# A change to a kernel

A Trainium2 kernel in Tile. Each change is traced through the code before it is run; then its result is given, and at the end why.

## The kernel

This version passes the check below. Parts that the changes do not touch are left out, as marked.

~~~python
from contextlib import ExitStack
import concourse.bass as bass
import concourse.tile as tile
from concourse import mybir
from concourse._compat import with_exitstack
from concourse.expressions import smin
from concourse.masks import make_identity
F32 = mybir.dt.float32
I32 = mybir.dt.int32
U32 = mybir.dt.uint32
AF = mybir.ActivationFunctionType
ALU = mybir.AluOpType
# ... lines 13 to 19 stand in the diff
EXTRA = SLOTS - FIRST
QUAD = 4
ZERO = 1024
NG = EXTRA // QUAD
XT = 6
LEAD = 4
# ... lines 26 to 28 left out
def after(tc, ins, others, kind, why):
    dep = mybir.DependencyInfo(kind, mybir.DependencyReason.DATA)
    for o in others:
        tc.add_manual_dep(ins.ins, o.ins.name, dep, reason=why)
class Scatters:
    def __init__(self, tc, key):
        self.tc, self.key, self.all, self.ended = tc, key, [], None
    def add(self, ins):
        tc = self.tc
        keep = [o.ins for o in self.all[:1]]
        tc.declare_no_dep(ins.ins, group=self.key, keep=keep, reason="distinct rows")
        tc.add_to_no_dep_group(self.key, ins.ins)
        if self.all:
            after(tc, ins, self.all[:1], mybir.DependencyClass.NoSync, "behind the first scatter")
        self.all.append(ins)
# ... lines 44 to 73 left out
):
    nc = tc.nc
    B, N, D = x.shape
    NT = N // P
    DH = D // P
    HN = 512
    NV = N // HN
    HT = HN // P
    const = ctx.enter_context(tc.tile_pool(name="const", bufs=1))
    dram = ctx.enter_context(tc.tile_pool(name="dram", bufs=1, space=bass.MemoryType.DRAM))
    small = ctx.enter_context(tc.tile_pool(name="small", bufs=4))
    psum = []
    def bank():
        return psum[-1].tile([P, HN], F32, tag="bank", name="bank")
    def psum_pool(stack, name, bufs):
        psum.append(stack.enter_context(tc.tile_pool(name=name, bufs=bufs, space=bass.MemoryType.PSUM)))
        return psum[-1]
    recent = []
# ... lines 92 to 103 left out
    adj_sb = const.tile([P, NT, N], F32, name="adj_sb")
    adj_v = adj.rearrange("(t p) v -> p t v", p=P)
    def load_first_weights(pool, queue):
        w = pool.tile([P, DH, 3, D], F32, name="w1")
# ... lines 108 to 110 left out
        wm = pool.tile([P, DH, D], F32, name="wm")
# ... lines 112 to 114 left out
    ident = const.tile([P, P], F32, name="ident")
    make_identity(nc, ident)
    def column(a, name):
        t = const.tile([P, DH], F32, name=name)
        nc.sync.dma_start(t, a.rearrange("(h p) -> p h", p=P))
        return t
    def everywhere(a, n, name):
        t = const.tile([P, n], F32, name=name)
        nc.sync.dma_start(t, bcast_rows(a, n))
        return t
    beta2 = everywhere(g0_beta2, 1, "beta2")
    beta3 = everywhere(g0_beta3, 1, "beta3")
    b1r = everywhere(g0_b1, D, "b1r")
    def transpose_weight(dst, src):
        ps = bank()
        for dh in range(DH):
            for eh in range(DH):
# ... lines 132 to 159 stand in the diff
    hT_d = dram.tile([GB, P, DH * N], F32, name="hT_d")
    NGR = B // GB
    u_d = [dram.tile([N, GB * D], F32, name=f"u{g}_d") for g in range(NGR)]
    v_d = [dram.tile([N, GB * D], F32, name=f"v{g}_d") for g in range(NGR)]
    DUMP = N * N
    SPARE = DUMP + XT * QUAD * P
    dense = [dram.tile([SPARE + N * SLOTS, GB], F32, name=f"dense{i}_d") for i in range(BUFS)]
    TABLE = NG * NT * P
    WORDS = 16
    extra_d = dram.tile([2 * TABLE, WORDS], F32, name="extra_d")
    slot_v = const.tile([P, NT, SLOTS], U32, name="slot_v")
    slot_a = const.tile([P, NT, SLOTS], F32, name="slot_a")
    slot_at = const.tile([P, NT, SLOTS], U32, name="slot_at")
    x_node = const.tile([P, XT, 1 + QUAD], U32, name="x_node")
    x_at = const.tile([P, XT, QUAD], U32, name="x_at")
    x_a = const.tile([P, XT, QUAD], F32, name="x_a")
# ... lines 176 to 184 stand in the diff
    def load_kept(pools, b):
        h = load_h(pools[0], b)
        hT = node_pairs(pools[0].tile([P, DH * N], F32, tag="wide", name="hT"))
        nc.sync.dma_start(hT.rearrange("p h n -> p (h n)"), hT_d[b])
        return h, hT
    def turned(pool, h):
        hT = node_pairs(pool.tile([P, DH * N], F32, tag="wide", name="hT"))
        for v in range(NV):
            for dh in range(DH):
                ps = bank()
                for c in range(HT):
                    t = v * HT + c
# ... lines 197 to 205 stand in the diff
        yield 2.4
        for t0 in range(0, NT, 2):
            st = st_pool.tile([P, 2, 3, D], F32, tag="st", name="st")
            for c in range(2):
                t = t0 + c
                ps, ps2 = bank(), bank()
                for dh in range(DH):
                    product(
                        ps, hT[:, dh, t * P : (t + 1) * P], w1[:, dh, :2, :].rearrange("p s k -> p (s k)"),
                        start=dh == 0, stop=dh == DH - 1,
                    )
                for dh in range(DH):
                    product(
                        ps2[:, :D], hT[:, dh, t * P : (t + 1) * P], w1[:, dh, 2, :],
                        start=dh == 0, stop=dh == DH - 1,
                    )
                nc.vector.tensor_tensor(st[:, c, 0, :], ps[:, :D], b1r, ALU.add)
                nc.scalar.activation(st[:, c, 1, :], ps[:, D:], AF.Copy)
                nc.scalar.activation(st[:, c, 2, :], ps2[:, :D], AF.Copy)
                yield 2.6
            ts = slice(t0, t0 + 2)
            for side, d in ((0, u_d[g]), (1, v_d[g])):
                view = d.rearrange("(t p) (c k) -> p t c k", p=P, c=GB)
# ... lines 229 to 235 stand in the diff
                cols = slice(v * HN, (v + 1) * HN)
                ps = bank()
                for ut in range(NT):
                    product(
                        ps, h[:, ut, dh * P : (dh + 1) * P], adj_sb[:, ut, cols],
                        start=ut == 0, stop=ut == NT - 1,
                    )
                nc.vector.tensor_tensor(mT[:, dh, cols], ps, hT[:, dh, cols], ALU.mult)
                yield 6.9
        zb = node_pairs(pools[1].tile([P, DH * N], F32, tag="wide", name="zb"))
        for v in range(NV):
            cols = slice(v * HN, (v + 1) * HN)
            for eh in range(DH):
                ps = bank()
                for dh in range(DH):
                    product(
                        ps, wm[:, dh, eh * P : (eh + 1) * P], mT[:, dh, cols], start=dh == 0, stop=dh == DH - 1,
                    )
                nc.vector.scalar_tensor_tensor(zb[:, eh, cols], hT[:, eh, cols], beta1, ps, ALU.mult, ALU.add)
            yield 3.4
        nc.sync.dma_start(zb_d[b], zb.rearrange("p h n -> p (h n)"))
    NF = NG * NT
    to_u = const.tile([P, NF], U32, name="to_u")
# ... lines 259 to 274 stand in the diff
        nc.gpsimd.memset(ones, 1.0)
        below = prep1.tile([P, P], F32, name="below")
        nc.gpsimd.affine_select(
            out=below, in_=ones, pattern=[[1, P]], compare_op=ALU.is_gt, fill=0.0, base=0, channel_multiplier=-1,
        )
        spare_row = prep1.tile([P, NF], F32, name="spare_row")
        nc.gpsimd.iota(
            spare_row, pattern=[[P, NF]], base=TABLE, channel_multiplier=1, allow_small_or_imprecise_dtypes=True
# ... lines 283 to 285 left out
        nc.gpsimd.iota(
            empty[:, :, 1 + 2 * QUAD : 1 + 3 * QUAD], pattern=[[QUAD * P, XT], [P, QUAD]], base=DUMP,
            channel_multiplier=1, allow_small_or_imprecise_dtypes=True,
        )
        nc.sync.dma_start(extra_d[: XT * P].rearrange("(i p) w -> p i w", p=P), empty)
        w2r = everywhere(g0_W2.rearrange("d o -> (d o)"), D, "w2r")
        b1c = column(g0_b1, "b1c")
        w2c = column(g0_W2.rearrange("d o -> (d o)"), "w2c")
        bac = column(g0_ba, "bac")
        bmc = column(g0_bm, "bmc")
        l1b = column(g1_b, "l1b")
        b2s = everywhere(g0_b2, 1, "b2s")
        beta1 = everywhere(g0_beta1, 1, "beta1")
# ... lines 299 to 326 stand in the diff
            left = prep.tile([P, N], F32, tag="left", name="left")
            nc.vector.tensor_scalar(left, row, 0.0, 0.0, ALU.not_equal, ALU.add, accum_out=there[:, t : t + 1])
            src = row
            for r in range(SLOTS // 8):
                s = slice(8 * r, 8 * r + 8)
                nc.vector.max(out=slot_a[:, t, s], in_=src)
                if r < SLOTS // 8 - 1:
                    nc.vector.match_replace(
# ... lines 335 to 341 stand in the diff
        full = prep1.tile([P, NG, NT], F32, name="full")
        for q in range(NG):
            nc.vector.tensor_scalar(full[:, q, :], slot_a[:, :, FIRST + QUAD * q], 0.0, None, ALU.is_gt)
        flags = full.rearrange("p g t -> p (g t)")
        ps = bank()
        nc.tensor.matmul(ps[:, :NF], below, flags, start=True, stop=True)
        ps2 = bank()
        nc.tensor.matmul(ps2[:, :NF], ones, flags, start=True, stop=True)
        held = prep1.tile([P, NT, SLOTS], F32, name="held")
        nc.vector.tensor_scalar(held, slot_a, 0.0, None, ALU.is_gt)
        counts = prep1.tile([P, 4], F32, name="counts")
        nc.vector.tensor_reduce(counts[:, 0:1], held, AX.XY, ALU.add)
        nc.vector.tensor_reduce(counts[:, 1:2], there, AX.X, ALU.add)
# ... lines 355 to 369 left out
        while step < NF:
            nxt = prep1.tile([P, NF], F32, name=f"run{step}")
            nc.vector.tensor_copy(nxt[:, :step], run[:, :step])
            nc.vector.tensor_tensor(nxt[:, step:], run[:, step:], run[:, : NF - step], ALU.add)
# ... lines 374 to 376 left out
        nc.vector.tensor_scalar(fits, run[:, NF - 1 : NF], float(XT * P), None, ALU.is_le)
        ok = const.tile([P, 1], I32, name="ok")
        nc.vector.scalar_tensor_tensor(ok, ps3[:, :1], 0.0, fits, ALU.is_equal, ALU.mult)
        to = prep1.tile([P, NF], F32, name="to")
        nc.vector.tensor_tensor(to, run, total, ALU.subtract)
        nc.vector.tensor_tensor(to, to, ps[:, :NF], ALU.add)
        nc.vector.tensor_tensor(to, to, spare_row, ALU.subtract)
        nc.vector.tensor_tensor(to, to, flags, ALU.mult)
        nc.vector.tensor_tensor(to_u, to, spare_row, ALU.add)
        more(1000)
# ... lines 387 to 395 stand in the diff
    def layers(pools, b, edge_sums, h, hT, w1, wm):
        wide, row, part = pools
        def wtile(name):
            return wide.tile([P, DH * N], F32, tag="wide", name=name)
        def feat_major(name):
            return wtile(name).rearrange("p (h n) -> p h n", h=DH)
        def node_major(name):
            return wtile(name).rearrange("p (t d) -> p t d", t=NT)
        mT = feat_major("mT")
        for dh in range(DH):
            for v in range(NV):
                cols = slice(v * HN, (v + 1) * HN)
                ps = bank()
# ... lines 409 to 415 left out
        for dh in range(DH):
# ... lines 417 to 420 left out
        for v in range(NV):
            cols = slice(v * HN, (v + 1) * HN)
# ... lines 423 to 433 left out
        for jt in range(NT):
# ... lines 435 to 444 left out
        for v in range(NV):
            cols = slice(v * HN, (v + 1) * HN)
            sums = [bank() for _ in range(DH)]
            for jt in range(NT):
                a = part.tile([P, HN], F32, tag="part", name="adjT_in")
                nc.sync.dma_start(a, adjT_d[jt][:, cols])
                for eh in range(DH):
                    nc.tensor.matmul(
                        sums[eh], y[:, jt, eh * P : (eh + 1) * P], a, start=jt == 0, stop=jt == NT - 1,
                    )
                if jt % 4 == 3:
                    yield
            for eh in range(DH):
                nc.scalar.activation(x1T[:, eh, cols], sums[eh], AF.Relu, bias=l1b[:, eh : eh + 1])
# ... lines 459 to 465 stand in the diff
                for dh in range(DH):
                    nc.tensor.matmul(
                        ps, rows[:, dh, :], xT[:, dh, v * HN : (v + 1) * HN],
                        start=dh == 0, stop=dh == DH - 1,
                    )
                nc.vector.tensor_scalar(frow[:, v * HN : (v + 1) * HN], ps, b2, None, ALU.add)
            fcol = small.tile([P, NT], F32, name="fcol")
            feats = node_major("feats")
            for jt in range(NT):
                ps = bank()
                for dh in range(DH):
                    nc.tensor.matmul(
                        ps[:, : D + 1], xT[:, dh, jt * P : (jt + 1) * P], wT[:, dh, :],
# ... lines 479 to 485 left out
            for v in range(NV):
                cols = slice(v * HN, (v + 1) * HN)
                eT = [wtile("eT").rearrange("p (t n) -> p t n", n=HN) for _ in range(2)]
                total = small.tile([P, HT], F32, name="total")
                for c in range(HT):
                    it = v * HT + c
# ... lines 492 to 533 left out
        def store(v, o):
            back = wtile("back").rearrange("p (t d) -> p t d", d=D)
            for c in range(HT):
                it = v * HT + c
# ... lines 538 to 545 left out
    with tc.If(listed > 0) as arm:
        with ExitStack() as stack:
            zs = stack.enter_context(tc.tile_pool(name="zs", bufs=2))
            slot_pool = stack.enter_context(tc.tile_pool(name="slots", bufs=LEAD + 2))
            wide_z = stack.enter_context(tc.tile_pool(name="wide_z", bufs=4))
            wide_t = stack.enter_context(tc.tile_pool(name="wide_t", bufs=5))
            acc_psum = stack.enter_context(tc.tile_pool(name="acc", bufs=4, space=bass.MemoryType.PSUM))
            psum_pool(stack, "banks", 4)
            gd_pool = stack.enter_context(tc.tile_pool(name="gd", bufs=4))
            gc_pool = stack.enter_context(tc.tile_pool(name="gc", bufs=2))
            put = [Scatters(tc, f"scores {g}") for g in range(NGR)]
            finished = []
            TW = NT * (D + 1)
            def acc_bank():
                return acc_psum.tile([P, HN], F32, tag="acc", name="acc")
# ... lines 561 to 564 left out
            def scatter(dst, at, src):
                return nc.gpsimd.indirect_dma_start(
                    out=dst[:], out_offset=bass.IndirectOffsetOnAxis(ap=at, axis=0), in_=src, in_offset=None,
                )
            def score_steps(pool):
                W = GB * D
                todo = [
                    (g, t, k) for g in range(NGR) for t in range(NT + XT) for k in range(FIRST if t < NT else QUAD)
# ... lines 573 to 578 stand in the diff
                )
                spare = pool.tile([P, NT, SLOTS], F32, name="spare")
                nc.gpsimd.iota(
                    spare, pattern=[[P * SLOTS, NT], [1, SLOTS]], base=SPARE, channel_multiplier=SLOTS,
                    allow_small_or_imprecise_dtypes=True,
                )
                held = pool.tile([P, NT, SLOTS], F32, name="held")
                where = pool.tile([P, NT, SLOTS], F32, name="where")
                for part in (slice(0, FIRST), slice(FIRST, SLOTS)):
                    for t in range(NT):
                        for lo in range(part.start, part.stop, 8):
                            sl = slice(lo, lo + 8)
                            nc.vector.max_index(slot_v[:, t, sl], slot_a[:, t, sl], adj_sb[:, t, :])
# ... lines 592 to 602 left out
                    nc.vector.tensor_tensor(slot_at[:, :, part], at, spare[:, :, part], ALU.add)
                    yield
                def to_extra_rows():
                    rows = pool.tile([P, NG, NT, WORDS], F32, name="xrows")
                    nc.gpsimd.memset(rows, 0.0)
                    for q in range(NG):
                        sl = slice(FIRST + QUAD * q, FIRST + QUAD * (q + 1))
                        nc.vector.tensor_copy(rows[:, q, :, 0], node)
                        nc.vector.tensor_copy(rows[:, q, :, 1 : 1 + QUAD], slot_v[:, :, sl])
                        nc.vector.tensor_copy(rows[:, q, :, 1 + QUAD : 1 + 2 * QUAD], slot_a[:, :, sl])
                        nc.vector.tensor_copy(rows[:, q, :, 1 + 2 * QUAD : 1 + 3 * QUAD], slot_at[:, :, sl])
                    moved = Scatters(tc, "extra rows")
# ... lines 615 to 629 stand in the diff
                    for _ in range(2 if len(waiting) > 4 else 1):
# ... lines 631 to 636 stand in the diff
                        ss[t] = small.tile([P, FIRST, GB], F32, tag="s", name="s")
                    s = ss[t]
                    add = nc.vector.tensor_tensor(z, z, u, ALU.add)
                    after(tc, add, recent[:1], mybir.DependencyClass.Sync, "keeps pace")
                    zk = z.rearrange("p (c k) -> p c k", k=D)
                    nc.vector.scalar_tensor_tensor(
                        zk, zk, 0.0, w2r[:, None, :].to_broadcast([P, GB, D]), ALU.max, ALU.mult
                    )
                    for c in range(GB):
                        nc.scalar.activation(zk[:, c, :], zk[:, c, :], AF.Copy, accum_out=s[:, k, c : c + 1])
                    if n == 8:
                        moved = to_extra_rows()
                    if k == slots - 1:
                        sv = s[:, :slots, :].rearrange("p s c -> p (s c)")
                        nc.scalar.activation(sv, sv, AF.Exp, bias=nb2, scale=-1.0)
                        nc.vector.tensor_scalar(sv, sv, 1.0, None, ALU.add)
                        nc.vector.reciprocal(sv, sv)
                        gt = small.tile([P, FIRST, GB], F32, tag="g", name="gt")
                        nc.vector.tensor_tensor(
                            gt[:, :slots, :], s[:, :slots, :],
                            av[:, :slots].unsqueeze(2).to_broadcast([P, slots, GB]), ALU.mult,
                        )
                        for j in range(slots):
                            waiting.append((put[g], dense[g % BUFS], at[:, j : j + 1], gt[:, j, :]))
                        if t == NT + XT - 1:
                            for group, *what in waiting:
# ... lines 663 to 671 stand in the diff
                    return FIRST, slot_v[:, t, :], slot_at[:, t, :], slot_a[:, t, :]
                return QUAD, x_node[:, t - NT, 1:], x_at[:, t - NT, :], x_a[:, t - NT, :]
            def fetch(us, zt, g, t, k):
                if k == 0:
                    u = us[g, t] = zs.tile([P, GB * D], F32, tag="u", name="u")
                    if t < NT:
                        nc.sync.dma_start(u, u_d[g][t * P : (t + 1) * P, :])
                    else:
                        gather(u, u_d[g], x_node[:, t - NT, 0:1])
                z = zt[g, t, k] = slot_pool.tile([P, GB * D], F32, tag="z", name="z")
                gather(z, v_d[g], lists(t)[1][:, k : k + 1])
            class Side:
                def __init__(self, steps):
                    self.steps, self.owed = steps, 0.0
                def along(self, main, rate):
                    for us in main:
                        self.owed += us * rate
# ... lines 689 to 694 stand in the diff
                side = Side(score_steps(own1))
# ... lines 696 to 737 stand in the diff
                    tops = small.tile([P, NV], F32, tag="tops", name="tops")
                    sh = small.tile([P, 4], F32, tag="shift", name="shift")
                    banks = []
                    for v in range(NV):
                        ps = bank()
                        for dh in range(DH):
                            product(
                                ps, rows[:, dh, :], xs[i][:, dh, v * HN : (v + 1) * HN],
# ... lines 746 to 748 left out
                        banks.append(ps)
# ... lines 750 to 752 left out
                    nc.vector.scalar_tensor_tensor(sh[:, 3:4], b2, 2.0, sh[:, 0:1], ALU.mult, ALU.add)
                    for v in range(NV):
                        nc.vector.tensor_scalar(
                            r[:, v * HN : (v + 1) * HN], banks[v], sh[:, 3:4], 0.0, ALU.add, ALU.max
                        )
                    nc.scalar.activation(r, r, AF.Exp, scale=-0.99)
                    rho.append(r)
                    shift.append(sh)
                    yield 3.4
                for i in range(2):
# ... lines 763 to 769 stand in the diff
                                start=dh == 0, stop=dh == DH - 1,
                            )
                        q = f[:, jt, D : D + 1]
                        nc.scalar.activation(q, ps[:, D : D + 1], AF.Exp, bias=shift[i][:, 1:2], scale=0.01)
                        nc.scalar.activation(
                            ta[:, jt : jt + 1], ps[:, D : D + 1], AF.Exp, bias=shift[i][:, 2:3], scale=0.99
                        )
                        if jt % 2:
                            nc.scalar.activation(f[:, jt, :D], ps[:, :D], AF.Identity, scale=q)
                        else:
                            nc.vector.tensor_scalar(f[:, jt, :D], ps[:, :D], q, None, ALU.mult)
                        yield 0.86
                    feats.append(f)
                    tau.append(ta)
                for i in range(2):
                    for v in range(NV):
# ... lines 786 to 792 stand in the diff
                            for c in range(HT):
                                product(
                                    acc[c][:, : D + 1], m[:, c * P : (c + 1) * P], feats[i][:, jt, :],
                                    start=jt == 0, stop=jt == NT - 1,
                                )
                            yield 1.7
                        share = small.tile([P, HT], F32, tag="share", name="share")
                        for c in range(HT):
                            nc.vector.reciprocal(share[:, c : c + 1], acc[c][:, D : D + 1])
                        finish(i, v, acc, share)
                        yield 1.2
            def with_edges(g, hw, z):
                view = dense[g % BUFS][:DUMP].rearrange("(t p v) b -> t p v b", p=P, v=N)
                QN = HN // 2
                for v in range(N // QN):
                    cols = slice(v * QN, (v + 1) * QN)
                    acc = [[acc_bank(), bank()] for _ in range(GB)]
                    for ut in range(NT):
                        gd = gd_pool.tile([P, QN, GB], F32, tag="gd", name="gd")
                        put[g].before(nc.sync.dma_start(gd, view[ut][:, cols, :]))
                        gc = gc_pool.tile([P, GB, QN], F32, tag="gc", name="gc")
# ... lines 814 to 827 left out
            def pair_layers(b, z, ahead):
                y = [node_major("y") for _ in range(2)]
                for jt in range(0, NT, 2):
                    for i in range(2):
# ... lines 832 to 838 left out
                        evacuate(y[i][:, jt : jt + 2, :], ps.rearrange("p (t d) -> p t d", t=2))
                        yield 1.7
                for v in range(NV):
                    cols = slice(v * HN, (v + 1) * HN)
                    acc = [[acc_bank() for _ in range(DH)] for _ in range(2)]
                    for jt in range(NT):
                        a = three.tile([P, HN], F32, tag="a", name="adjT_in")
                        nc.sync.dma_start(a, adjT_d[jt][:, cols])
                        for i in range(2):
                            for eh in range(DH):
                                product(
                                    acc[i][eh], y[i][:, jt, eh * P : (eh + 1) * P], a,
                                    start=jt == 0, stop=jt == NT - 1,
                                )
# ... lines 853 to 872 stand in the diff
                biased = [False, False]
                def third(i, v, acc, share):
                    if not biased[i]:
# ... lines 876 to 882 stand in the diff
                        it = v * HT + c
                        for k in range(2):
                            for dh in range(DH):
                                nc.tensor.transpose(
# ... lines 887 to 907 stand in the diff
                    next(side.steps)
                side.along(with_edges(g, hw, z), RATE[1])
                side.along(pair_layers(g * GB, z[:2], lambda: None), RATE[1])
                side.along(pair_layers(g * GB + 2, z[2:], lambda: ahead(g + 1)), RATE[1])
            assert next(side.steps, "end") == "end"
            psum.pop()
    with arm.Else():
        with ExitStack() as stack:
            wide = stack.enter_context(tc.tile_pool(name="dwide", bufs=9))
            row = stack.enter_context(tc.tile_pool(name="drow", bufs=6))
            hid_pool = stack.enter_context(tc.tile_pool(name="dhid", bufs=8))
            part = stack.enter_context(tc.tile_pool(name="dpart", bufs=4))
            own = stack.enter_context(tc.tile_pool(name="dstrip", bufs=1))
# ... lines 921 to 926 stand in the diff
            nc.vector.memset(strip, 0.0)
            for kh in range(DH):
                nc.vector.tensor_copy(strip[:, kh, Q - 1 : Q], w2c[:, kh : kh + 1])
            def every_pair(hT):
                preU = wide.tile([P, DH * N], F32, tag="wide", name="preU").rearrange("p (h n) -> p h n", h=DH)
                preV = wide.tile([P, DH * N], F32, tag="wide", name="preV").rearrange("p (h n) -> p h n", h=DH)
                for kh in range(DH):
                    for v in range(NV):
                        cols = slice(v * HN, (v + 1) * HN)
                        for side, dst in ((0, preU), (1, preV)):
                            ps = bank()
                            for dh in range(DH):
                                nc.tensor.matmul(
                                    ps, w1[:, dh, side, kh * P : (kh + 1) * P], hT[:, dh, cols],
# ... lines 941 to 990 left out
            with tc.For_i(0, B, 1) as b:
                h = load_h(wide, b)
                hT = turned(wide, h)
# ... lines 994 to 1004 left out
def kernel(**inputs):
# ... lines 1006 to 1012 left out
    for name in _INS:
        a = _np.ascontiguousarray(inputs[name])
        arrays[f"in_{name}_dram"] = a
        args.append(nc.dram_tensor(f"in_{name}_dram", a.shape, _mybir.dt.from_np(a.dtype), kind="ExternalInput").ap())
    shape = tuple(_np.shape(inputs["x"]))
    args.append(nc.dram_tensor("out_0_dram", shape, F32, kind="ExternalOutput").ap())
# ... lines 1019 to 1022 left out
~~~

## The check

Each version is built for the chip and then run in the instruction-level simulator with its race detector on. The run must end, and the outputs must be finite and agree with the reference within bounds. A version can fail by a data race, a semaphore race, a deadlock, NaN or inf, wrong values, a read of memory that it has not written, or a refusal by the build. The simulator fills memory that was never written with NaN and refuses most reads of bytes that still belong to an earlier tile. Tile gives a tile its slot at its first write; tiles of one tag take their slots in the order in which the code first writes them, while other ready work may be reordered; a deadlock over slots is found when the kernel is built.

## Change 1, to the kernel above

~~~diff
--- before.py
+++ after.py
@@ -13,7 +13,7 @@
 AX = mybir.AxisListType
 P = 128
 GB = 4
-BUFS = 3
+BUFS = 2
 RATE = (0.28, 0.235)
 SLOTS = 32
 FIRST = 16
@@ -132,28 +132,46 @@
                 at = (dh * DH + eh) * P
                 nc.tensor.transpose(ps[:, at : at + P], src[:, eh, dh * P : (dh + 1) * P], ident)
         nc.scalar.activation(dst, ps.rearrange("p (h d) -> p h d", h=DH), AF.Copy)
-    def gat_weights(prep, W1, W2, b2, bias2, name):
-        nat = load_natural(prep, W1)
-        w2 = column(W2, f"{name}_w2")
-        wT = const.tile([P, DH, D + 1], F32, name=f"{name}_wT")
-        transpose_weight(wT[:, :, :D], nat)
-        ps = bank()
-        for dh in range(DH):
-            for oh in range(DH):
-                nc.tensor.matmul(
-                    ps[:, dh : dh + 1], nat[:, oh, dh * P : (dh + 1) * P], w2[:, oh : oh + 1],
-                    start=oh == 0, stop=oh == DH - 1,
-                )
-        nc.vector.tensor_copy(wT[:, :, D], ps[:, :DH])
-        rows = const.tile([P, DH, P], F32, name=f"{name}_rows")
-        for dh in range(DH):
-            nc.vector.tensor_copy(rows[:, dh, :], wT[:, dh, D : D + 1].to_broadcast([P, P]))
-        b2 = everywhere(b2, 1, f"{name}_b2")
-        return wT, rows, b2, column(bias2, f"{name}_bias2c")
-    def load_natural(prep, a):
-        t = prep.tile([P, DH, D], F32, tag="nat", name="nat")
-        nc.scalar.dma_start(t, a.rearrange("(c p) k -> p c k", p=P))
+    class Attention:
+        def __init__(self, W1, W2, b2, bias2, name):
+            self.W1 = W1
+            self.w2 = column(W2, f"{name}_w2")
+            self.b2 = everywhere(b2, 1, f"{name}_b2")
+            self.bias2 = column(bias2, f"{name}_bias2c")
+            self.wT = const.tile([P, DH, D + 1], F32, name=f"{name}_wT")
+            self.rows = const.tile([P, DH, P], F32, name=f"{name}_rows")
+        def prepare(self, stage):
+            nat = load_natural(stage, self.W1)
+            transpose_weight(self.wT[:, :, :D], nat)
+            ps = bank()
+            for dh in range(DH):
+                for oh in range(DH):
+                    nc.tensor.matmul(
+                        ps[:, dh : dh + 1], nat[:, oh, dh * P : (dh + 1) * P], self.w2[:, oh : oh + 1],
+                        start=oh == 0, stop=oh == DH - 1,
+                    )
+            nc.vector.tensor_copy(self.wT[:, :, D], ps[:, :DH])
+            for dh in range(DH):
+                nc.vector.tensor_copy(self.rows[:, dh, :], self.wT[:, dh, D : D + 1].to_broadcast([P, P]))
+    def load_natural(stage, a):
+        t = stage(DH * D).rearrange("p (c k) -> p c k", c=DH)
+        nc.sync.dma_start(t, a.rearrange("(c p) k -> p c k", p=P))
         return t
+    def prepare(stage):
+        transpose_weight(l1wT, load_natural(stage, g1_W))
+        for gat in (gat2, gat3):
+            gat.prepare(stage)
+        yield 1
+        for jt in range(NT):
+            st = stage(N)
+            for v in range(NV):
+                ps = bank()
+                for c in range(HT):
+                    it = v * HT + c
+                    nc.tensor.transpose(ps[:, c * P : (c + 1) * P], adj_sb[:, it, jt * P : (jt + 1) * P], ident)
+                nc.scalar.activation(st[:, v * HN : (v + 1) * HN], ps, AF.Copy)
+            nc.sync.dma_start(adjT_d[jt], st)
+            yield 1.2
     adjT_d = dram.tile([NT, P, N], F32, name="adjT_d")
     zb_d = dram.tile([B, P, DH * N], F32, name="zb_d")
     hw_d = dram.tile([B, P, NT * D], F32, name="hw_d")
@@ -176,9 +194,11 @@
     def zero_pieces(i):
         flat = dense[i][:DUMP].rearrange("(c p r) b -> c p (r b)", p=P, r=ZERO // GB)
         return [flat[c] for c in range(flat.shape[0])]
-    def load_h(pool, b, tag="wide"):
-        h = pool.tile([P, NT, D], F32, tag=tag, name="h")
-        nc.sync.dma_start(h, x[b].rearrange("(t p) d -> p t d", p=P))
+    def load_h(pool, b, pieces=1):
+        h = pool.tile([P, NT, D], F32, tag="wide", name="h")
+        n = NT // pieces
+        for t in range(0, NT, n):
+            nc.sync.dma_start(h[:, t : t + n, :], x[b, t * P : (t + n) * P].rearrange("(t p) d -> p t d", p=P))
         return h
     def node_pairs(t):
         return t.rearrange("p (h n) -> p h n", h=DH)
@@ -197,9 +217,8 @@
                     nc.tensor.transpose(ps[:, c * P : (c + 1) * P], h[:, t, dh * P : (dh + 1) * P], ident)
                 evacuate(hT[:, dh, v * HN : (v + 1) * HN], ps)
         return hT
-    def edge_sides(pools, st_pool, b, w1, keep=False):
+    def edge_sides(pools, st_pool, b, w1, h, keep=False):
         g, bl = divmod(b, GB)
-        h = load_h(pools[0], b)
         hT = turned(pools[0], h)
         if keep:
             nc.sync.dma_start(hT_d[bl], hT.rearrange("p h n -> p (h n)"))
@@ -229,7 +248,7 @@
                 nc.sync.dma_start(view[:, ts, bl, :], st[:, :, side, :])
             nc.sync.dma_start(hw_d[b].rearrange("p (t d) -> p t d", t=NT)[:, ts, :], st[:, :, 2, :])
         return h, hT
-    def without_edges(pools, b, h, hT, wm):
+    def without_edges(pools, b, h, hT, wm, bank):
         mT = node_pairs(pools[1].tile([P, DH * N], F32, tag="wide", name="mT"))
         for dh in range(DH):
             for v in range(NV):
@@ -259,16 +278,17 @@
     with ExitStack() as stack:
         prep = stack.enter_context(tc.tile_pool(name="prep", bufs=3))
         prep1 = stack.enter_context(tc.tile_pool(name="prep1", bufs=1))
-        early = stack.enter_context(tc.tile_pool(name="early", bufs=6))
+        early = stack.enter_context(tc.tile_pool(name="early", bufs=8))
         psum_pool(stack, "psum", 8)
         w1, wm = load_first_weights(prep1, nc.scalar)
         def first_group():
             for b in range(GB):
-                yield from edge_sides((early, early), prep, b, w1, keep=True)
-        work = [first_group()]
-        next(work[0])
+                yield from edge_sides((early, early), prep, b, w1, hs[b], keep=True)
+        hs = [load_h(early, b, pieces=1 if b else 4) for b in range(2)]
         for t in range(NT):
             nc.sync.dma_start(adj_sb[:, t, :], adj_v[:, t, :])
+        hs += [load_h(early, b) for b in range(2, GB)]
+        work = first_group()
         zero = prep1.tile([P, ZERO], F32, name="zero")
         nc.gpsimd.memset(zero, 0.0)
         ones = prep1.tile([P, P], F32, name="ones")
@@ -299,28 +319,17 @@
         nb2 = const.tile([P, 1], F32, name="nb2")
         zbias = const.tile([P, DH], F32, name="zbias")
         l1wT = const.tile([P, DH, D], F32, name="l1wT")
-        def transposed_adj():
-            for jt in range(NT):
-                st = prep.tile([P, N], F32, tag="adjT", name="adjT")
-                for v in range(NV):
-                    ps = bank()
-                    for c in range(HT):
-                        it = v * HT + c
-                        nc.tensor.transpose(ps[:, c * P : (c + 1) * P], adj_sb[:, it, jt * P : (jt + 1) * P], ident)
-                    nc.scalar.activation(st[:, v * HN : (v + 1) * HN], ps, AF.Copy)
-                nc.sync.dma_start(adjT_d[jt], st)
-                yield 1.2
-        work.append(transposed_adj())
+        gat2 = Attention(g2_W1, g2_W2, g2_b2, g2_bias2, "g2")
+        gat3 = Attention(g3_W1, g3_W2, g3_b2, g3_bias2, "g3")
         zeros = [p for i in range(BUFS) for p in zero_pieces(i)]
         def clear():
             if zeros:
                 after(
-                    tc, nc.sync.dma_start(zeros.pop(0), zero), recent[:1], mybir.DependencyClass.Sync, "keeps pace"
+                    tc, nc.scalar.dma_start(zeros.pop(0), zero), recent[:1], mybir.DependencyClass.Sync, "keeps pace"
                 )
         def more(n):
             for _ in range(n):
-                while work and next(work[0], "end") == "end":
-                    work.pop(0)
+                next(work, None)
         there = prep1.tile([P, NT], F32, name="there")
         for t in range(NT):
             row = adj_sb[:, t, :]
@@ -335,7 +344,7 @@
                         out=left, in_to_replace=slot_a[:, t, s], in_values=src, imm_value=-1.0
                     )
                     src = left
-            more(3)
+            more(4)
             if t > 2:
                 clear()
                 clear()
@@ -387,9 +396,6 @@
         nc.vector.tensor_scalar(nb2, b2s, -1.0, None, ALU.mult)
         nc.vector.tensor_scalar(zbias, bac, beta2, None, ALU.mult)
         nc.vector.scalar_tensor_tensor(zbias, bmc, beta3, zbias, ALU.mult, ALU.add)
-        transpose_weight(l1wT, load_natural(prep, g1_W))
-        gat2 = gat_weights(prep, g2_W1, g2_W2, g2_b2, g2_bias2, "g2")
-        gat3 = gat_weights(prep, g3_W1, g3_W2, g3_b2, g3_bias2, "g3")
         psum.pop()
     listed = nc.values_load(ok[0:1, 0:1], min_val=0, max_val=1)
     by_scalar[0] = False
@@ -459,7 +465,7 @@
                 nc.vector.tensor_tensor(x1T[:, eh, cols], x1T[:, eh, cols], zT[:, eh, cols], ALU.add)
             yield
         def gat(xT, weights, name, emit):
-            wT, rows, b2, bias2 = weights
+            wT, rows, b2, bias2 = weights.wT, weights.rows, weights.b2, weights.bias2
             frow = row.tile([P, N], F32, tag="row", name="frow")
             for v in range(NV):
                 ps = bank()
@@ -573,6 +579,7 @@
                 ]
                 us, zt, ss = {}, {}, {}
                 waiting = []
+                moving = []
                 node = pool.tile([P, NT], F32, name="node")
                 nc.gpsimd.iota(
                     node, pattern=[[P, NT]], base=0, channel_multiplier=1, allow_small_or_imprecise_dtypes=True
@@ -615,15 +622,18 @@
                     for q in range(NG):
                         for t in range(NT):
                             k = q * NT + t
-                            waiting.append((moved, extra_d, to_u[:, k : k + 1], rows[:, q, t, :]))
+                            moving.append((moved, extra_d, to_u[:, k : k + 1], rows[:, q, t, :]))
                     return moved
                 def from_extra_rows(moved):
                     got = pool.tile([P, XT, WORDS], F32, name="got")
                     moved.before(nc.sync.dma_start(got, extra_d[: XT * P].rearrange("(i p) w -> p i w", p=P)))
-                    nc.vector.tensor_copy(x_node, got[:, :, : 1 + QUAD])
+                    after(
+                        tc, nc.vector.tensor_copy(x_node, got[:, :, : 1 + QUAD]), recent[:1],
+                        mybir.DependencyClass.Sync, "keeps pace",
+                    )
                     nc.vector.tensor_copy(x_a, got[:, :, 1 + QUAD : 1 + 2 * QUAD])
                     nc.vector.tensor_copy(x_at, got[:, :, 1 + 2 * QUAD : 1 + 3 * QUAD])
-                moved = None
+                moved, arrive = None, 0
                 for n, (g, t, k) in enumerate(todo):
                     if n + LEAD < len(todo):
                         fetch(us, zt, *todo[n + LEAD])
@@ -631,6 +641,10 @@
                         if waiting:
                             group, *what = waiting.pop(0)
                             group.add(scatter(*what))
+                    if moving:
+                        group, *what = moving.pop(0)
+                        group.add(scatter(*what))
+                        arrive = n + 16
                     slots, _, at, av = lists(t)
                     z, u = zt.pop((g, t, k)), us[g, t]
                     if k == 0:
@@ -663,9 +677,8 @@
                                 group.add(scatter(*what))
                             waiting.clear()
                             finished.append(g)
-                    if moved and len(moved.all) == NF:
+                    if moved and not moving and n == arrive:
                         from_extra_rows(moved)
-                        moved = None
                     yield
             def lists(t):
                 if t < NT:
@@ -689,6 +702,20 @@
                         while self.owed >= 1:
                             self.owed -= 1
                             next(self.steps, None)
+            def ttile(name):
+                return wide_t.tile([P, TW], F32, tag="wide", name=name)
+            def node_major(name):
+                return ttile(name)[:, : NT * D].rearrange("p (t d) -> p t d", t=NT)
+            first_hw = []
+            def load_hw(b):
+                hw = node_major("hw")
+                nc.sync.dma_start(hw, hw_d[b].rearrange("p (t d) -> p t d", t=NT))
+                return hw
+            def load_z(g):
+                z = [node_pairs(wide_z.tile([P, DH * N], F32, tag="wide", name="z")) for _ in range(GB)]
+                for i in range(GB):
+                    nc.sync.dma_start(z[i], node_pairs(zb_d[g * GB + i]))
+                return z
             with ExitStack() as first:
                 own1 = first.enter_context(tc.tile_pool(name="own1", bufs=1))
                 st_pool = first.enter_context(tc.tile_pool(name="st", bufs=2))
@@ -696,42 +723,38 @@
                 w1, wm = load_first_weights(own1, nc.sync)
                 zero = own1.tile([P, ZERO], F32, name="zero")
                 nc.gpsimd.memset(zero, 0.0)
+                def stage(n):
+                    return st_pool.tile([P, 2 * 3 * D], F32, tag="st", name="stage")[:, :n]
                 def score_free():
                     pools = (wide_t, wide_z)
+                    kept = [load_kept(pools, 0)]
+                    yield from prepare(stage)
                     for b in range(B):
                         if b < GB:
-                            h, hT = load_kept(pools, b)
+                            h, hT = kept.pop() if kept else load_kept(pools, b)
                         else:
-                            h, hT = yield from edge_sides(pools, st_pool, b, w1)
-                        yield from without_edges(pools, b, h, hT, wm)
+                            h, hT = yield from edge_sides(pools, st_pool, b, w1, load_h(pools[0], b))
+                        if b == B - 1:
+                            first_hw.extend(load_hw(i) for i in range(GB - 1))
+                        yield from without_edges(pools, b, h, hT, wm, acc_bank)
                 def with_zeros(main):
                     for n, us in enumerate(main):
-                        if n < 24 or n % 2:
+                        if n < 24 or n % 3 == 0:
                             clear()
                         yield us
                 side.along(with_zeros(score_free()), RATE[0])
                 assert not zeros
             two = stack.enter_context(tc.tile_pool(name="two", bufs=2))
             three = stack.enter_context(tc.tile_pool(name="three", bufs=3))
+            four = stack.enter_context(tc.tile_pool(name="four", bufs=4))
             ea = adj_sb
-            nc.sync.dma_start(ea, adjT_d.rearrange("t p n -> p t n"))
+            first_hw.append(load_hw(GB - 1))
+            loaded = [(first_hw, load_z(0))]
             for jt in range(NT):
+                nc.sync.dma_start(ea[:, jt, :], adjT_d[jt])
                 nc.scalar.activation(ea[:, jt, :], ea[:, jt, :], AF.Exp)
-            def ttile(name):
-                return wide_t.tile([P, TW], F32, tag="wide", name=name)
-            def node_major(name):
-                return ttile(name)[:, : NT * D].rearrange("p (t d) -> p t d", t=NT)
-            def load_group(g):
-                hw, z = [], []
-                for i in range(GB):
-                    hw.append(node_major("hw"))
-                    nc.sync.dma_start(hw[i], hw_d[g * GB + i].rearrange("p (t d) -> p t d", t=NT))
-                for i in range(GB):
-                    z.append(node_pairs(wide_z.tile([P, TW], F32, tag="wide", name="z")[:, : DH * N]))
-                    nc.sync.dma_start(z[i], node_pairs(zb_d[g * GB + i]))
-                return hw, z
             def attention(xs, weights, finish):
-                wT, rows, b2, bias2 = weights
+                wT, rows, b2 = weights.wT, weights.rows, weights.b2
                 rho, feats, tau, shift = [], [], [], []
                 for i in range(2):
                     r = two.tile([P, N], F32, tag="rho", name="rho")
@@ -763,7 +786,7 @@
                     f = ttile("feats").rearrange("p (t d) -> p t d", t=NT)
                     ta = small.tile([P, NT], F32, tag="tau", name="tau")
                     for jt in range(NT):
-                        ps = bank()
+                        ps = bank() if jt % 2 else acc_bank()
                         for dh in range(DH):
                             product(
                                 ps[:, : D + 1], xs[i][:, dh, jt * P : (jt + 1) * P], wT[:, dh, :],
@@ -786,7 +809,7 @@
                         cols = slice(v * HN, (v + 1) * HN)
                         acc = [acc_bank() for _ in range(HT)]
                         for jt in range(NT):
-                            m = three.tile([P, HN], F32, tag="m", name="m")
+                            m = four.tile([P, HN], F32, tag="m", name="m")
                             nc.vector.scalar_tensor_tensor(
                                 m, rho[i][:, cols], tau[i][:, jt : jt + 1], ea[:, jt, cols], ALU.max, ALU.mult
                             )
@@ -853,20 +876,20 @@
                         yield 3.4
                     for i in range(2):
                         for eh in range(DH):
-                            r = two.tile([P, HN], F32, tag="r", name="r")
+                            r = four.tile([P, HN], F32, tag="m", name="r")
                             nc.scalar.activation(r, acc[i][eh], AF.Relu, bias=l1b[:, eh : eh + 1])
                             nc.vector.tensor_tensor(z[i][:, eh, cols], z[i][:, eh, cols], r, ALU.add)
                 def second(i, v, acc, share):
                     cols = slice(v * HN, (v + 1) * HN)
                     ps = [bank() for _ in range(DH)]
                     for c in range(HT):
-                        val = two.tile([P, D], F32, tag="val", name="val")
+                        val = four.tile([P, 2, D], F32, tag="st", name="val")[:, 0, :]
                         nc.scalar.activation(val, acc[c][:, :D], AF.Identity, scale=share[:, c : c + 1])
                         for dh in range(DH):
                             nc.tensor.transpose(ps[dh][:, c * P : (c + 1) * P], val[:, dh * P : (dh + 1) * P], ident)
                     for dh in range(DH):
                         nc.vector.scalar_tensor_tensor(
-                            z[i][:, dh, cols], ps[dh], gat2[3][:, dh : dh + 1], z[i][:, dh, cols], ALU.add, ALU.add
+                            z[i][:, dh, cols], ps[dh], gat2.bias2[:, dh : dh + 1], z[i][:, dh, cols], ALU.add, ALU.add
                         )
                 yield from attention(z, gat2, second)
                 ahead()
@@ -876,7 +899,7 @@
                         biased[i] = True
                         for dh in range(DH):
                             nc.scalar.activation(
-                                z[i][:, dh, :], z[i][:, dh, :], AF.Identity, bias=gat3[3][:, dh : dh + 1]
+                                z[i][:, dh, :], z[i][:, dh, :], AF.Identity, bias=gat3.bias2[:, dh : dh + 1]
                             )
                     for c in range(0, HT, 2):
                         ps = bank()
@@ -887,21 +910,20 @@
                                     ps[:, k * D + dh * P : k * D + (dh + 1) * P],
                                     z[i][:, dh, (it + k) * P : (it + k + 1) * P], ident,
                                 )
-                        st = two.tile([P, 2, D], F32, tag="st", name="st")
+                        st = four.tile([P, 2, D], F32, tag="st", name="st")
                         for k in range(2):
                             nc.scalar.activation(
                                 st[:, k, :], acc[c + k][:, :D], AF.Identity, scale=share[:, c + k : c + k + 1]
                             )
                         both = st.rearrange("p t d -> p (t d)")
                         nc.vector.tensor_tensor(both, both, ps, ALU.add)
-                        nc.sync.dma_start(
+                        nc.scalar.dma_start(
                             out[b + i, it * P : (it + 2) * P].rearrange("(t p) d -> p t d", p=P), st
                         )
                 yield from attention(z, gat3, third)
-            loaded = [load_group(0)]
             def ahead(g):
                 if g < NGR:
-                    loaded.append(load_group(g))
+                    loaded.append(([load_hw(g * GB + i) for i in range(GB)], load_z(g)))
             for g in range(NGR):
                 hw, z = loaded.pop(0)
                 while g not in finished:
@@ -921,6 +943,8 @@
             psum_s = stack.enter_context(tc.tile_pool(name="dpsum_s", bufs=1, space=bass.MemoryType.PSUM))
             psum_pool(stack, "dpsum", 6)
             w1, wm = load_first_weights(own, nc.scalar)
+            for _ in prepare(lambda n: wide.tile([P, DH * N], F32, tag="wide", name="stage")[:, :n]):
+                pass
             Q = 32
             NQ = P // Q
             strip = own.tile([P, DH, 2 * Q - 1], F32, name="strip")
~~~

### Trace

1. The hunks in order.
 - `BUFS` 3 → 2: DRAM tiles `dense`, the list `zeros`, the index `g % BUFS`.
 - `gat_weights` → class `Attention` plus `prepare(stage)`: const tiles `wT`, `rows`, `l1wT`, DRAM `adjT_d`, tag "bank".
 - `load_h` gains `pieces` and loses `tag`; `edge_sides` takes `h`; `without_edges` takes `bank`.
 - `early` 6 → 8, `hs` preloaded, `work` is one generator, `more(4)`, `clear` on the scalar queue.
 - Transposed adjacency and weight work leave prep.
 - `layers` reads attributes of `weights`.
 - `moving` and `arrive` split the extra-row scatters from `waiting`.
 - `load_hw`, `load_z` and `first_hw` replace `load_group`; `with_zeros` uses `n % 3`; pool `four` carries "m" and "st".
 - `feats` alternates PSUM pools; output stores go to the scalar queue; the Else arm drains `prepare`.

2. Sizes. The constants and shapes fit N = 1024, D = 256, NT = 8, DH = 2, NV = 2, HT = 4. B is not printed. The old assertion `assert not zeros` bounds it: three tables of 4M floats in pieces of 128 × 1024 give 96 clears. Prep does two for t = 3..7, so 10. The old main had 6 yields for b < 4 and 15 afterwards. B = 8 gives 84 yields and 24 + 30 + 10 = 64 clears, too few; B = 12 gives 94. B = 16 gives 204 yields and 124. Barring hidden clears, B is at least 16; B = 16 and NGR = 4 are taken below.

3. Does the new clear rate still empty `zeros`? There are 64 pieces, of which 10 go in prep. `prepare` yields 1 + 8 = 9, so main has 213 yields: 24 clears for n < 24, then 63 multiples of three. 87 is at least 54, and the assertion holds.

4. Could a clear be traced after a scatter into the same table, wiping scores? Table 0 needs 22 clears in main, n = 0..21. New main time before the last of them is 10.6 + 2 × 34.4 = 79.4, plus 6.9 for n = 21 itself; at 0.28 that is about 24 side steps. Formerly 22 clears spanned about 120 µs, or 33 steps. Group 0's first scatter needs k = 15 and the setup yields. The old order had more side steps behind the same clears. Table 1's last clear falls near n = 111, about 450 µs or 126 steps; group 1's first scatter comes after step 152 + 16. Table 1 is ordered; in table 0 the last clears write the rows of the last nodes, not those of t = 0, which are scattered first.

5. Does group 2 overwrite table 0 before `with_edges(0)` is traced? A group has 8 × 16 + 6 × 4 = 152 steps. Score-free main is 10.6 + 16 × 34.4 + 12 × 23.2 = 839 µs, or 235 steps. `with_edges(0)` adds perhaps 26 (its yields are left out). About 261 is far below 304 + 16, where group 2 first scatters. Later groups take roughly 455 µs of pair work plus the edges, about 132 steps. `with_edges(1)` ends near 393, below group 3's 456 + 16. Two tables suffice, and the same cells are rewritten because the adjacency is shared.

6. Is that reuse synchronised? In `Scatters.add` only group-mates are declared free. The first scatter keeps its dependencies on readers of the old table, and later ones are queued behind it by the NoSync edge on GpSimd. A wait on the first holds the issue of the rest. Here the readers are traced earlier, so the WAR edge exists.

7. The extra rows. `to_extra_rows` runs at n = 8, after that trip's pop. Pops happen at n = 9..40, 32 entries = NF. `arrive` becomes 56, and `from_extra_rows(moved)` fires once at n = 56 with `moving` empty. The load passes through `moved.before`. The first use of `x_node` is the fetch at n = 124, so it is written in time. At n = 0 `moved` is None, so `arrive = 0` does nothing. `rows` and `got` sit in own1, finished long before that scope closes.

8. Who writes `l1wT`, `wT`, `rows` and `adjT_d`? In the If arm `score_free` runs `yield from prepare(stage)` before the b loop; readers come in `pair_layers` and the `ea` load. In the Else arm the `for _ in prepare(...)` loop drains it before `tc.For_i`. Both arms are covered. `stage(N)` is 1024 of 1536 floats, `stage(DH * D)` is 512; the Else stage is 2048 wide. Transposes write 512 fp32, one bank.

9. Is `adj_sb` still natural when transposed? `ea[:, jt, :]` is loaded only after all of `score_free`, so the transposes and `max_index` are traced first. The reload reads `adjT_d[jt]`, written by the DMA in `prepare`. Tracked edges cover both.

10. Slots in prep: four `h` and four `hT` fit `early` = 8. `hs` is bound before the generator first runs, and `next(work, None)` tolerates the end. With `pieces=4`, n = 2 and t = 0, 2, 4, 6 cover all rows.

11. Slots in `wide_t` (5): at b = 15, h and hT plus three hw make five. `load_hw(3)` comes after `without_edges`, whose reads release h. `load_z(0)` takes four `wide_z` slots once mT and zb drain. No cycle here. In `ahead`, four hw precede two `feats`, which counts six against five; the old text called `load_group` at the same point with the same order. The printed lines do not explain how that count is met, but the change adds no tile to it.

12. PSUM: acc 4 + banks 4 = 8. `without_edges` takes acc while no other acc is live. `feats` takes acc on even jt, before `acc = [acc_bank() ...]` of the sums and after earlier ones are read. Each is released by its ScalarE or VectorE reads.

13. Space. Prep adds 2 × 8 KiB in `early` and drops 3 × (4 + 2) KiB of "adjT" and "nat". Late pools were two (4+2+1+2) × 2 = 18 plus three 12 = 30 KiB; now 8 + 6 + 16 = 30 KiB, and `wide_z` shrinks by 32 bytes a slot. No growth.

14. Operands. `val` is `[:, 0, :]` of a [P, 2, D] tile in SBUF, legal for ScalarE writing and as a transpose source. Clears and output stores on the scalar queue are plain HWDGE copies, which the Trainium skill's DMA page allows. The page warns that completion is not FIFO per queue; Tile's semaphores carry the order. `prepare` does not call `product`, so the first clears may depend on an entry of `recent` from before the If; that instruction is already traced, and no cycle follows.

15. Weighing. No fault was followed to a failure. The riskiest new access is group 2's scatter into `dense[0]` after `with_edges(0)`; the step count of item 5 and the kept dependency of the first scatter (`tc.declare_no_dep` with `group=self.key` frees only group-mates) close it. What remains is the slot count of item 11 and the left-out yields. The forecast is a pass.

Verdict before the run: it passes the check (chance of passing: 80 in 100).

### Result

The version deadlocked.

~~~text
DeadlockException: Deadlock detected!
Tile gc_11249 (needed by I-11250, InstActivation from kernel.py::837) is waiting for a slot of tag 'gc' (without tag= or offset=, a tile's tag is its name) of pool 'gc' (bufs=2); all of that tag's slots are held by gc_11205, gc_11227.
Tile gd_11343 (needed by I-11344, InstDMACopy from kernel.py::835) is waiting for a slot of tag 'gd' (without tag= or offset=, a tile's tag is its name) of pool 'gd' (bufs=4); all of that tag's slots are held by gd_11247, gd_11259, gd_11286, gd_11315.
Tile z_10493 (needed by I-10497, InstDMACopy from kernel.py::717) is waiting for a slot of tag 'wide' of pool 'wide_z' (bufs=4); all of that tag's slots are held by z_10491, z_10492, z_6737, z_6738.
Tile adjT_in_12135 (needed by I-12136, InstDMACopy from kernel.py::869) is waiting for a slot of tag 'a' of pool 'three' (bufs=3); all of that tag's slots are held by adjT_in_12097, adjT_in_12113, adjT_in_12119.
Tile feats_10627 (needed by I-10632, InstActivation from kernel.py::796) is waiting for a slot of tag 'wide' of pool 'wide_t' (bufs=5); all of that tag's slots are held by feats_10555, hw_10483, hw_10485, hw_10487, hw_10489.
Tile acc_10687 (needed by I-10693, InstMatmult from kernel.py::93) is waiting for a slot of tag 'acc' (without tag= or offset=, a tile's tag is its name) of pool 'acc' (bufs=4); all of that tag's slots are held by acc_10629, acc_10641, acc_10653, acc_10675.
Tile bank_10794 (needed by I-10795, InstMatmult from kernel.py::909) is waiting for a slot of tag 'bank' (without tag= or offset=, a tile's tag is its name) of pool 'banks' (bufs=4); all of that tag's slots are held by bank_10635, bank_10647, bank_10669, bank_10681.
Tile u_11679 (needed by I-11680, InstDMACopy from kernel.py::691) is waiting for a slot of tag 'u' (without tag= or offset=, a tile's tag is its name) of pool 'zs' (bufs=2); all of that tag's slots are held by u_10581, u_11158.
[cut]
~~~

## Why change 1 failed

Another version passed the same check. Against the failing version:

~~~diff
--- before.py
+++ after.py
@@ -753,7 +753,7 @@
             for jt in range(NT):
                 nc.sync.dma_start(ea[:, jt, :], adjT_d[jt])
                 nc.scalar.activation(ea[:, jt, :], ea[:, jt, :], AF.Exp)
-            def attention(xs, weights, finish):
+            def attention(xs, weights, finish, then=lambda: None):
                 wT, rows, b2 = weights.wT, weights.rows, weights.b2
                 rho, feats, tau, shift = [], [], [], []
                 for i in range(2):
@@ -804,6 +804,7 @@
                         yield 0.86
                     feats.append(f)
                     tau.append(ta)
+                then()
                 for i in range(2):
                     for v in range(NV):
                         cols = slice(v * HN, (v + 1) * HN)
@@ -892,7 +893,6 @@
                             z[i][:, dh, cols], ps[dh], gat2.bias2[:, dh : dh + 1], z[i][:, dh, cols], ALU.add, ALU.add
                         )
                 yield from attention(z, gat2, second)
-                ahead()
                 biased = [False, False]
                 def third(i, v, acc, share):
                     if not biased[i]:
@@ -920,7 +920,7 @@
                         nc.scalar.dma_start(
                             out[b + i, it * P : (it + 2) * P].rearrange("(t p) d -> p t d", p=P), st
                         )
-                yield from attention(z, gat3, third)
+                yield from attention(z, gat3, third, ahead)
             def ahead(g):
                 if g < NGR:
                     loaded.append(([load_hw(g * GB + i) for i in range(GB)], load_z(g)))
~~~

The rule comes from the message and the stated order of first writes within a tag. `ahead()` stands before `attention(z, gat3, third)`, so four hw tiles are written first. With `feats_10555` they fill the five `wide_t` slots, and `feats_10627` waits.

The passing kernel had this shortage too. Its projections used `ps = bank()`, leaving tag "acc" free. The `i = 0` products read only `feats[0]`. `third` could empty the first accumulators into its two `st` tiles, and the `v = 1` products could then finish, so `feats[0]` freed a slot for `feats[1]`.

Change 1 wrote `ps = bank() if jt % 2 else acc_bank()`. The second input's eight projections now hold four acc tiles (`acc_10629`, `acc_10641`, `acc_10653`, `acc_10675`) and four banks, all waiting to be evacuated into `feats_10627`. Likely `acc_10687` is the first `i = 0` accumulator, queued behind them. So `feats_10555` is never fully read. The hw tiles cannot go either: the next group's edge work needs later acc tiles and all four z tiles, while `z_6737` and `z_6738` await `third`.

The repair passes `ahead` as `then` and calls `then()` after both feats loops. Both feats get slots, three hw follow, and the fourth waits for a feats release that nothing blocks. That cures the cycle.

On a chip. The build stops while the instructions are being ordered, so no program exists and nothing reaches a chip.

The trace in hindsight. Step 11 went wrong. It counted "six against five", then set it aside because the old text had "the same order" and "the change adds no tile to it". Its statement that the printed lines do not explain how the count is met is false: `feats[i][:, jt, :]` inside `for i in range(2)` shows that `feats[0]` can be released before `feats[1]` is written, provided the `i = 0` accumulators get slots.

Step 12 then closed the one line that removes this escape. "`feats` takes acc on even jt, before `acc = [acc_bank() ...]`" is exactly the hazard. It assumed that each projection is released by its ScalarE or VectorE reads, without checking that the instruction which reads it and first writes `feats[1]` could get a `wide_t` slot. Joining the two steps gives the cycle: eight projections of `feats[1]` exactly fill four acc and four bank slots.

Step 15 also named the wrong greatest risk; the reuse of `dense[0]` does not appear in the printed part of the message.

To carry over. When a change moves tiles into another slot tag, find where a shortage in the passing kernel was resolved by an early release, and check that the moved tiles do not now stand ahead, in that tag's order, of the work that makes the release.
